# A change to a kernel

A Trainium2 kernel in Tile for eight cores. Each change is traced through the code before it is run; then its result is given, and at the end why.

## The inputs

From the reference program:

~~~python
kernel_name = 'mk_adj_preln_d2_adj_r2_7ee320'
~~~

The reference program's inputs, by name, type and shape, before any split over the cores:

~~~text
x: bfloat16 [8192, 128]
adj: bfloat16 [8192, 8192]
L0_gnn_W: bfloat16 [128, 128]
L0_gnn_b: bfloat16 [128]
L1_gnn_gcn_w: bfloat16 [128, 128]
L1_gnn_gcn_b: bfloat16 [128]
L1_gnn_ln_g: bfloat16 [128]
L1_gnn_ln_b: bfloat16 [128]
L1_gnn_w_in: bfloat16 [128, 512]
L1_gnn_conv_w: bfloat16 [256, 4]
L1_gnn_conv_b: bfloat16 [256]
L1_gnn_w_xp: bfloat16 [256, 40]
L1_gnn_w_dt: bfloat16 [8, 256]
L1_gnn_b_dt: bfloat16 [256]
L1_gnn_A_log: bfloat16 [256, 16]
L1_gnn_D_skip: bfloat16 [256]
L1_gnn_w_out: bfloat16 [256, 128]
~~~

## The kernel

This version passes the check below.

~~~python
from collections import deque
import numpy as np
import concourse.bass as bass
import concourse.tile as tile
from concourse import mybir
from concourse.masks import make_identity
BF = mybir.dt.bfloat16
F32 = mybir.dt.float32
AF = mybir.ActivationFunctionType
ALU = mybir.AluOpType
PSUM = bass.MemoryType.PSUM
def input_shard_spec():
    return {}
def kernel(tc, ins, outs):
    nc = tc.nc
    V, S, G, T = nc.vector, nc.scalar, nc.gpsimd, nc.tensor
    x, adj, out = ins["x"], ins["adj"], outs[0]
    W0, b0 = ins["L0_gnn_W"], ins["L0_gnn_b"]
    gcn_w, gcn_b = ins["L1_gnn_gcn_w"], ins["L1_gnn_gcn_b"]
    ln_g, ln_b = ins["L1_gnn_ln_g"], ins["L1_gnn_ln_b"]
    w_in, conv_w, conv_b = ins["L1_gnn_w_in"], ins["L1_gnn_conv_w"], ins["L1_gnn_conv_b"]
    w_xp, w_dt, b_dt = ins["L1_gnn_w_xp"], ins["L1_gnn_w_dt"], ins["L1_gnn_b_dt"]
    A_log, D_skip, w_out = ins["L1_gnn_A_log"], ins["L1_gnn_D_skip"], ins["L1_gnn_w_out"]
    S.preload_act_table_set("natural_log_exp_and_others")
    pid = nc.sync.partition_id()
    waves = [[0], [1], [2, 3], [4, 5], [6, 7]]
    pairs = [[0, 1], [2, 3], [4, 5], [6, 7]]
    NW = len(waves)
    wof = {b: (w, j) for w, bl in enumerate(waves) for j, b in enumerate(bl)}
    NB = [len(bl) for bl in waves]
    rv = [nc.dram_tensor(f"rv{b}", [4, 16, 8, 128], BF, kind="Internal") for b in range(8)]
    bcr = [nc.dram_tensor(f"bcr{b}", [32, 8, 128], BF, kind="Internal") for b in range(8)]
    oall = [nc.dram_tensor(f"oall{b}", [8, 128, 128], BF, kind="Internal") for b in range(8)]
    mask_c = nc.inline_tensor(np.array([[0.0]] + [[1.0]] * 7, np.float32))
    per = tc.alloc_tile_pool(name="per", bufs=1)
    big = tc.alloc_tile_pool(name="big", bufs=1)
    BB = 64 * 128 * 2
    adjT = [big.tile([128, 64, NB[w] * 128], BF, name=f"adjT{w}", offset=waves[w][0] * BB) for w in range(NW)]
    haloT = per.tile([128, 64, 24], BF, name="haloT")
    h2all = per.tile([128, 8, 1024], BF, name="h2all")
    x1 = per.tile([128, 8, 128], F32, name="x1")
    ident = per.tile([128, 128], BF, name="ident")
    identf = per.tile([128, 128], F32, name="identf")
    yr = [per.tile([128, 2, 128], BF, name=f"yr{b}") for b in range(8)]
    drecv = [y[0:8, :, :].rearrange("p h t -> p (h t)").bitcast(F32) for y in yr]
    epsc = per.tile([128, 2], F32, name="epsc")
    WT = per.tile([128, 128], BF, name="WT")
    gw = per.tile([128, 128], BF, name="gw")
    b0bc = per.tile([128, 128], BF, name="b0bc")
    Wk = per.tile([128, 4, 256], BF, name="Wk")
    wz = per.tile([128, 256], BF, name="wz")
    wbc = per.tile([128, 2, 32], BF, name="wbc")
    wo = per.tile([128, 2, 128], BF, name="wo")
    vec = per.tile([128, 14], F32, name="vec")
    vb = per.tile([128, 9], BF, name="vb")
    Asc = per.tile([128, 4], F32, name="Asc")
    mask = per.tile([128, 1], F32, name="mask")
    selY = per.tile([128, 32], BF, name="selY")
    Cm = per.tile([128, 128], BF, name="Cm")
    J1 = per.tile([128, 128], BF, name="J1")
    dinv_own = per.tile([128, 8], F32, name="dinv_own")
    dinv = per.tile([128, 8, 8], F32, name="dinv")
    rr = per.tile([128, 8], F32, name="rr")
    h3h = per.tile([128, 24], BF, name="h3h")
    W2 = per.tile([128, 2, 256], BF, name="W2")
    mb = per.tile([128, 1], F32, name="mb")
    SO = 7 * BB
    wnat = big.tile([128, 128], BF, name="wnat", offset=SO)
    wxc = big.tile([128, 256], BF, name="wxc", offset=SO + 256)
    cwb = big.tile([128, 1024], BF, name="cwb", offset=SO + 768)
    wxp = big.tile([128, 2, 40], BF, name="wxp", offset=SO + 3072)
    wdt = big.tile([8, 256], BF, name="wdt", offset=SO + 3328)
    wxT = big.tile([8, 2, 128], BF, name="wxT", offset=SO + 3840)
    av = big.tile([128, 4], BF, name="av", offset=SO + 2816)
    ae = big.tile([128, 4], F32, name="ae", offset=SO + 2848)
    gb, gv, bv = vec[:, 0:1], vec[:, 1:2], vec[:, 2:3]
    cb, ncb, zb, nzb, bdt, Dk = vec[:, 3:5], vec[:, 5:7], vec[:, 7:9], vec[:, 9:11], vec[:, 11:13], vb[:, 5:7]
    hp = tc.alloc_tile_pool(name="hp", bufs=1)
    hall = hp.tile([128, 8, 1024], BF, name="hall")
    xo = hp.tile([128, 8, 128], BF, name="xo")
    h0 = hp.tile([128, 8, 128], BF, name="h0")
    shared = [hall[:], h2all[:]] + [y[:] for y in yr]
    shared += [t[:, :, :, :] for t in rv] + [t[:, :, :] for t in bcr] + [t[:, :, :] for t in oall]
    with tc.collective(replica_groups=[list(range(8))], shared_outs=shared, sems=16 + 4 * 8) as cc, tc.manual_schedule():
        sems = list(cc.sems)
        make_identity(nc, ident[:])
        make_identity(nc, identf[:])
        V.memset(epsc[:, 0:1], 1e-5)
        V.memset(epsc[:, 1:2], 1e-9)
        V.memset(J1[:], 1.0 / 128)
        G.tensor_tensor(Cm[:], ident[:], J1[:], op=ALU.subtract)
        idv = ident[:].rearrange("p (g d) -> p g d", g=4)
        G.tensor_add(selY[:], idv[:, 0, :], idv[:, 1, :])
        G.tensor_add(selY[:], selY[:], idv[:, 2, :])
        G.tensor_add(selY[:], selY[:], idv[:, 3, :])
        with tc.tile_pool(name="warm", bufs=1, space=PSUM) as wps:
            wt_ = wps.tile([128, 128], BF, name="wt_")
            for _ in range(40):
                T.transpose(wt_[:], ident[:], ident[:])
        def rstd(dst, src, eps):
            S.activation(dst, src, AF.Ln, bias=epsc[:, 0:1] if eps == 1e-5 else epsc[:, 1:2])
            S.activation(dst, dst, AF.Exp, scale=-0.5)
        lp = tc.alloc_tile_pool(name="ln0", bufs=1)
        xv = x[:, :].rearrange("(b c p) m -> c p b m", c=8, p=128)
        nc.sync.dma_start(out=xo[:], in_=xv[bass.ds(pid, 1)].rearrange("c p b m -> (c p) b m"))
        def layer0_norm():
            st = lp.tile([128, 8, 6], F32, name="st")
            mv = lp.tile([128, 8, 2], F32, name="mv")
            for b in range(8):
                V.bn_stats(out=st[:, b, :], in_=xo[:, b, :])
            for b in range(8):
                V.bn_aggr(out=mv[:, b, :], in_=st[:, b, :])
            for b in range(8):
                V.tensor_scalar(h0[:, b, :], xo[:, b, :], mv[:, b, 0:1], 0.0, op0=ALU.subtract, op1=ALU.max)
            S.activation(rr[:], mv[:, :, 1], AF.Ln, bias=epsc[:, 0:1])
            S.activation(rr[:], rr[:], AF.Copy, scale=-0.5)
        def send_h0(p):
            sl = slice(p * 256, p * 256 + 256)
            sm_ = sems[0] if p == 0 else sems[12 + p]
            inc = cc.remote_dma_broadcast_einops(hall[:, :, sl], h0[:, 2 * p:2 * p + 2, :].rearrange("p b f -> p (b f)"),
                                                 remote_sem=sm_, repeat="R p c -> S p R c")
            cc.wait_inc(sm_, inc, acquire=[hall[:, :, sl]])
        Av = A_log[:, :].rearrange("(h s p) (g i) -> s h g p i", h=2, s=8, g=4)
        small = deque([
            (wnat[:], W0[:, :]),
            (cwb[:], conv_w[:, :].rearrange("c k -> (c k)").unsqueeze(0).to_broadcast([128, 1024])),
            (wxc[:], w_in[:, 0:256]),
            (wxp[:], w_xp[:, :].rearrange("(h p) c -> p h c", h=2)),
            (wdt[:], w_dt[:, :]),
            (vb[:, 2:3], ln_b[:].unsqueeze(1)),
            (wz[:], w_in[:, 256:512]),
            (vb[:, 3:5], conv_b[:].rearrange("(h p) -> p h", h=2)),
            (vb[:, 0:1], gcn_b[:].unsqueeze(1)),
            (vb[:, 1:2], ln_g[:].unsqueeze(1)),
            (vb[:, 7:9], b_dt[:].rearrange("(h p) -> p h", h=2)),
        ] + [(av[g * 32 + h * 16:g * 32 + h * 16 + 16, :], Av[bass.ds(pid, 1), h, g, :, :].rearrange("s p i -> (s p) i"))
             for g in range(4) for h in range(2)] + [
            (mask[:], mask_c[bass.ds(pid, 1), :].to_broadcast([128, 1])),
            (b0bc[:], b0[:].unsqueeze(0).to_broadcast([128, 128])),
            (gw[:], gcn_w[:, :]),
            (vb[:, 5:7], D_skip[:].rearrange("(h p) -> p h", h=2)),
            (wo[:], w_out[:, :].rearrange("(h p) c -> p h c", h=2)),
        ])
        def load_small():
            if small:
                o, i = small.popleft()
                nc.sync.dma_start(out=o, in_=i)
        def setup_compute(ps, ps2):
            T.transpose(ps[:, 0:64].bitcast(BF), wnat[:], ident[:])
            for h in range(2):
                T.transpose(ps2[0:8, h * 64:h * 64 + 64].bitcast(BF), wxp[:, h, 0:8], ident[:])
            V.tensor_copy(WT[:], ps[:, 0:64].bitcast(BF))
            V.tensor_copy(wxT[:].rearrange("p h c -> p (h c)"), ps2[0:8, 0:128].bitcast(BF))
            cwv = cwb[:].rearrange("p (c k) -> p k c", k=4)
            for k in range(4):
                G.tensor_tensor(Wk[:, k, :], wxc[:], cwv[:, k, :], op=ALU.mult)
            for h in range(2):
                for w in range(2):
                    G.tensor_copy(wbc[:, h, :].rearrange("p (g w i) -> p w g i", g=4, w=2)[:, w, :, :],
                                  wxp[:, h, 8 + 16 * w:24 + 16 * w].rearrange("p (g i) -> p g i", g=4))
        def setup_w2(ps, h, j):
            T.matmul(ps[:, 0:128], lhsT=wxT[:, h, :], rhs=wdt[:, j * 128:(j + 1) * 128], start=True, stop=True)
            V.tensor_copy(W2[:, h, j * 128:(j + 1) * 128], ps[:, 0:128])
        def setup_vec():
            G.tensor_copy(vec[:, 0:3], vb[:, 0:3])
            G.tensor_copy(bdt, vb[:, 7:9])
            S.activation(ae[:], av[:], AF.Exp)
            V.tensor_scalar(Asc[:], ae[:], -1.0, 0.0, op0=ALU.mult, op1=ALU.add)
            V.tensor_scalar(mb[:], mask[:], -1.0, bv, op0=ALU.add, op1=ALU.mult)
        def setup_bias(ps):
            lb = vb[:, 2:3]
            for h in range(2):
                for tap in range(4):
                    T.matmul(ps[:, h:h + 1], lhsT=Wk[:, tap, h * 128:(h + 1) * 128], rhs=lb, start=(tap == 0), stop=(tap == 3))
            for h in range(2):
                T.matmul(ps[:, 2 + h:3 + h], lhsT=wz[:, h * 128:(h + 1) * 128], rhs=lb, start=True, stop=True)
            V.tensor_tensor(cb, ps[:, 0:2], vb[:, 3:5], op=ALU.add)
            V.tensor_copy(zb, ps[:, 2:4])
            V.tensor_scalar(ncb, cb, -1.0, 0.0, op0=ALU.mult, op1=ALU.add)
            V.tensor_scalar(nzb, zb, -1.0, 0.0, op0=ALU.mult, op1=ALU.add)
        adv = adj[:, :].rearrange("(b c p) m -> c b p m", c=8, p=128)
        adh = adj[:, :].rearrange("(a q) m -> a q m", q=128)
        acc0 = tc.alloc_tile_pool(name="acc0", bufs=1, space=PSUM)
        a0 = acc0.tile([128, 8, 128], F32, name="a0")
        npool = tc.alloc_tile_pool(name="nat", bufs=5)
        sm = tc.alloc_tile_pool(name="sm", bufs=2)
        tps = tc.alloc_tile_pool(name="tp", bufs=2, space=PSUM)
        dps = tc.alloc_tile_pool(name="dps", bufs=2, space=PSUM)
        def hblk(c, b):
            return hall[:, c, b * 128:(b + 1) * 128]
        def arhs(q, b):
            w, j = wof[b]
            return adjT[w][:, q, j * 128:(j + 1) * 128]
        started = set()
        def mm0(s, p):
            bank = p // 4
            first = bank not in started
            started.add(bank)
            for c in range(8):
                T.matmul(a0[:, p, :], lhsT=hblk(c, s), rhs=arhs(s * 8 + c, p), start=first and c == 0,
                         stop=(s == 7 and c == 7), skip_group_check=True)
        pend = deque()
        def drain(n):
            while pend and n > 0:
                mm0(*pend.popleft())
                n -= 1
        dps_t = {}
        dsums = {}
        def load(b, kc):
            nt = npool.tile([128, 2048], BF, name="nt")
            cs = slice(kc * 2048, kc * 2048 + 2048)
            nc.sync.dma_start(out=nt[:], in_=adv[bass.ds(pid, 1), b, :, cs].rearrange("a p m -> (a p) m"))
            return nt
        hnat = big.tile([24, 8192], BF, name="hnat", offset=6 * BB)
        def load_halo():
            nc.sync.dma_start(out=hnat[0:3, :], in_=adh[bass.ds((pid + 63) % 64, 1), 125:128, :].rearrange("a p m -> (a p) m"))
            nc.sync.dma_start(out=hnat[3:24, :], in_=adh[bass.ds(pid + 7, 7, step=8), 125:128, :])
        jkA = h2all[:, 0:2, :].rearrange("p c f -> p (c f)")
        jkD = h2all[:, 2:4, :].rearrange("p c f -> p (c f)")
        def degree(b, kc, nt):
            if kc == 0:
                dsums[b] = sm.tile([128, 5], F32, name="dp")
            dp = dsums[b]
            if kc == 3:
                V.tensor_scalar(jkD[:, 0:1280], nt[:, 0:1280], 1.0, 0.0, op0=ALU.mult, op1=ALU.add, accum_out=dp[:, 3:4])
                S.activation(jkA[:, 0:768], nt[:, 1280:2048], AF.Copy, accum_out=dp[:, 4:5])
            elif kc == 0:
                fd = h2all[:, 4 + b % 2, :]
                G.tensor_tensor(fd, nt[:, 0:1024], nt[:, 1024:2048], op=ALU.add)
            else:
                S.activation(jkA, nt[:], AF.Copy, accum_out=dp[:, kc:kc + 1])
            if kc == 1:
                S.activation(jkA[:, 0:1024], h2all[:, 4 + b % 2, :], AF.Copy, accum_out=dp[:, 0:1])
        pts = {}
        def transp(b, kc, nt):
            pt = tps.tile([128, 16, 128], BF, name="pt")
            pts[b, kc] = pt
            rows = 128 if b < 8 else 24
            for c in range(16):
                o = c * 128 + (kc * 2048 if b == 8 else 0)
                T.transpose(pt[:, c, 0:rows], nt[0:rows, o:o + 128], ident[0:rows, 0:rows])
        def evac(b, kc):
            pt = pts.pop((b, kc))
            qs = slice(kc * 16, kc * 16 + 16)
            if b < 8:
                w, j = wof[b]
                V.tensor_copy(adjT[w][:, qs, j * 128:(j + 1) * 128], pt[:])
            else:
                V.tensor_copy(haloT[:, qs, :], pt[:, :, 0:24])
        def sum_d(b):
            dsum = sm.tile([128, 1], F32, name="dsum")
            V.tensor_reduce(out=dsum[:], in_=dsums[b][:], op=ALU.add, axis=mybir.AxisListType.X)
            S.activation(dsum[:], dsum[:], AF.Ln, bias=epsc[:, 1:2])
            rss[b] = sm.tile([128, 1], F32, name="rs")
            S.activation(rss[b][:], dsum[:], AF.Exp, scale=-0.5, bias=rr[:, b:b + 1])
            S.activation(dinv_own[:, b:b + 1], dsum[:], AF.Exp, scale=-0.5)
        rss = {}
        def send_d(b):
            dr = dps.tile([128, 136], F32, name="dr")
            dps_t[b] = dr
            T.matmul(dr[0:1, 0:128], lhsT=rss[b][:], rhs=identf[:], start=True, stop=True)
            dsend = sm.tile([1, 128], F32, name="dsend")
            V.tensor_copy(dsend[:], dr[0:1, 0:128])
            inc = cc.remote_dma_broadcast_einops(drecv[b], dsend[:], remote_sem=sems[1 + b],
                                                 repeat="R p c -> S (R p) c")
            cc.wait_inc(sems[1 + b], inc, acquire=[drecv[b]])
        def recv_d(b):
            dr = dps_t[b]
            T.transpose(dr[:, 128:136], drecv[b], identf[0:8, 0:8])
            V.tensor_copy(dinv[:, b, :], dr[:, 128:136])
            if b == 7:
                for c in range(8):
                    V.tensor_scalar(hblk(c, b), hblk(c, b), dinv[:, b, c:c + 1], 0.0, op0=ALU.mult, op1=ALU.add)
            else:
                hb = hall[:, :, b * 128:(b + 1) * 128]
                G.tensor_tensor(hb, hb, dinv[:, b, :].unsqueeze(2).to_broadcast([128, 8, 128]), op=ALU.mult)
        known, loaded = [], []
        def know(b):
            known.append(b)
            for p in loaded:
                pend.append((b, p))
        def have(b):
            loaded.append(b)
            for k in known:
                pend.append((k, b))
        nts = {}
        order = [(b, kc) for b in range(8) for kc in range(4)]
        nload = 0
        def load_upto(n):
            nonlocal nload
            while nload < min(n, 32):
                nts[order[nload]] = load(*order[nload])
                nload += 1
        load_upto(4)
        layer0_norm()
        send_h0(0)
        load_halo()
        for t, (b, kc) in enumerate(order):
            load_upto(t + 1)
            nt = nts.pop((b, kc))
            degree(b, kc, nt)
            if kc == 3:
                sum_d(b)
            transp(b, kc, nt)
            if kc == 0 and b > 0:
                send_d(b - 1)
            drain(1 + (t % 2 if t < 28 else 1))
            evac(b, kc)
            if kc == 2 and b > 0:
                recv_d(b - 1)
            if kc == 3:
                have(b)
                if b > 0:
                    know(b - 1)
            if kc == 2 and b in (0, 2, 4):
                send_h0(b // 2 + 1)
            load_upto(t + 5)
            load_small()
            if t == 3:
                for k2 in range(4):
                    transp(8, k2, hnat)
                    evac(8, k2)
            if (b, kc) == (2, 3):
                setup_compute(dps.tile([128, 136], F32, name="dr"), dps.tile([128, 136], F32, name="dr"))
            if 12 <= t < 16:
                setup_w2(dps.tile([128, 136], F32, name="dr"), (t - 12) // 2, t % 2)
            if (b, kc) == (4, 2):
                setup_bias(dps.tile([128, 136], F32, name="dr"))
            if (b, kc) == (5, 2):
                setup_vec()
        while small:
            load_small()
        rest = sorted(pend, key=lambda sp: sp[1] // 4)
        pend.clear()
        pend.extend(rest)
        drain(1)
        send_d(7)
        drain(8)
        recv_d(7)
        drain(len([1 for sp in pend if sp[1] < 4]))
        st = lp.tile([128, 8, 6], F32, name="st1")
        mv = lp.tile([128, 8, 2], F32, name="mv1")
        h2 = h0
        for hf in range(2):
            drain(100 if hf else 0)
            for p in range(4 * hf, 4 * hf + 4):
                mm0(7, p)
            s0 = sm.tile([128, 4, 128], BF, name="s0")
            S.activation(s0[:], a0[:, 4 * hf:4 * hf + 4, :], AF.Copy)
            if hf == 0:
                s0a = s0
        for hf, s0 in ((0, s0a), (1, s0)):
            po = tps.tile([128, 4, 128], F32, name="po", tag="pt")
            for i in range(4):
                T.matmul(po[:, i, :], lhsT=s0[:, i, :], rhs=WT[:], start=True, stop=True)
            for i in range(4):
                b = hf * 4 + i
                tmp = sm.tile([128, 128], F32, name="tmp")
                V.scalar_tensor_tensor(tmp[:], po[:, i, :], dinv_own[:, b:b + 1], b0bc[:], op0=ALU.mult, op1=ALU.add)
                V.scalar_tensor_tensor(x1[:, b, :], tmp[:], 0.0, xo[:, b, :], op0=ALU.max, op1=ALU.add)
                V.bn_stats(out=st[:, b, :], in_=x1[:, b, :])
                V.bn_aggr(out=mv[:, b, :], in_=st[:, b, :])
                if i % 2 == 1:
                    pr = slice(b - 1, b + 1)
                    rstd(mv[:, pr, 1], mv[:, pr, 1], 1e-5)
                    for c in (b - 1, b):
                        V.tensor_scalar(h2[:, c, :], x1[:, c, :], mv[:, c, 0:1], 0.0, op0=ALU.subtract, op1=ALU.max)
                        S.activation(h2[:, c, :], h2[:, c, :], AF.Copy, scale=mv[:, c, 1:2])
                    p = b // 2
                    sl = slice(p * 256, p * 256 + 256)
                    inc = cc.remote_dma_broadcast_einops(h2all[:, :, sl], h2[:, b - 1:b + 1, :].rearrange("p b f -> p (b f)"),
                                                         remote_sem=sems[9 + p], repeat="R p c -> S p R c")
                    cc.wait_inc(sems[9 + p], inc, acquire=[h2all[:, :, sl]])
        for pool in (dps, tps, sm, npool, acc0, lp, hp):
            pool.release()
        fr = tc.alloc_tile_pool(name="fr", bufs=1)
        keep = tc.alloc_tile_pool(name="keep", bufs=1)
        sc = tc.alloc_tile_pool(name="sc", bufs=2)
        ps = tc.alloc_tile_pool(name="ps1", bufs=1, space=PSUM)
        uD, sz = {}, {}
        def front(w):
            bl, nb_ = waves[w], NB[w]
            n = nb_ * 128
            m = n + 24 if w == 0 else n
            a1 = ps.tile([128, 256], F32, name="a1")
            if w == 0:
                a1h = ps.tile([128, 256], F32, name="a1h", tag="H", bufs=2)
            for q in range(64):
                b, c = q // 8, q % 8
                T.matmul(a1[:, 0:n], lhsT=h2all[:, c, b * 128:(b + 1) * 128], rhs=adjT[w][:, q, :],
                         start=(q == 0), stop=(q == 63))
                if w == 0:
                    T.matmul(a1h[:, 0:24], lhsT=h2all[:, c, b * 128:(b + 1) * 128], rhs=haloT[:, q, :],
                             start=(q == 0), stop=(q == 63))
                if w >= 2 and q % 16 == 15 and q < 63:
                    yield
            yield
            s1 = fr.tile([128, 256], BF, name="s1")
            S.activation(s1[:, 0:n], a1[:, 0:n], AF.Copy)
            if w == 0:
                S.activation(s1[:, n:m], a1h[:, 0:24], AF.Copy)
            hps = ps.tile([128, 256], F32, name="hps", tag="H", bufs=2)
            T.matmul(hps[:, 0:m], lhsT=gw[:], rhs=s1[:, 0:m], start=True, stop=True)
            hr = fr.tile([128, 256], BF, name="hr")
            S.activation(hr[:, 0:m], hps[:, 0:m], AF.Relu, bias=gb)
            cen = ps.tile([128, 256], F32, name="cen", tag="H", bufs=2)
            T.matmul(cen[:, 0:m], lhsT=Cm[:], rhs=hr[:, 0:m], start=True, stop=True)
            sq = fr.tile([128, 256], BF, name="sq")
            S.activation(sq[:, 0:m], cen[:, 0:m], AF.Square)
            var = ps.tile([128, 256], F32, name="var", tag="H", bufs=2)
            T.matmul(var[:, 0:m], lhsT=J1[:], rhs=sq[:, 0:m], start=True, stop=True)
            rs = fr.tile([128, 256], F32, name="rs")
            rstd(rs[:, 0:m], var[:, 0:m], 1e-5)
            yield
            h3 = fr.tile([128, 2, 131], BF, name="h3")
            V.scalar_tensor_tensor(h3[:, 0:nb_, 3:131], cen[:, 0:n].rearrange("p (j t) -> p j t", t=128), gv,
                                   rs[:, 0:n].rearrange("p (j t) -> p j t", t=128), op0=ALU.mult, op1=ALU.mult)
            if w == 0:
                V.scalar_tensor_tensor(h3h[:], cen[:, n:m], gv, rs[:, n:m], op0=ALU.mult, op1=ALU.mult)
                V.tensor_scalar(h3h[:, 0:3], h3h[:, 0:3], mask[:, 0:1], mb[:, 0:1], op0=ALU.mult, op1=ALU.add)
            V.tensor_copy(h3[:, 0:nb_, 0:3], h3h[:, bl[0] * 3:bl[0] * 3 + nb_ * 3].rearrange("p (j r) -> p j r", r=3))
            xc = ps.tile([128, 2, 2, 128], F32, name="xc")
            zp = ps.tile([128, 2, 2, 128], F32, name="zp")
            for h in range(2):
                for j in range(nb_):
                    for tap in range(4):
                        T.matmul(xc[:, h, j, :], lhsT=Wk[:, tap, h * 128:(h + 1) * 128], rhs=h3[:, j, tap:tap + 128],
                                 start=(tap == 0), stop=(tap == 3))
            e1 = fr.tile([128, 2, 2, 128], F32, name="e1")
            e1v = e1[:, :, 0:nb_, :]
            for h in range(2):
                S.activation(e1[:, h, 0:nb_, :], xc[:, h, 0:nb_, :], AF.Exp, scale=-1.0, bias=ncb[:, h:h + 1])
            S.activation(e1v, e1v, AF.Ln, bias=1.0)
            S.activation(e1v, e1v, AF.Exp, scale=-1.0)
            for h in range(2):
                T.matmul(zp[:, h, 0:nb_, :], lhsT=wz[:, h * 128:(h + 1) * 128], rhs=h3[:, 0:nb_, 3:131], start=True, stop=True)
            yield
            u = fr.tile([128, 2, 2, 128], BF, name="u")
            for h in range(2):
                V.scalar_tensor_tensor(u[:, h, 0:nb_, :], xc[:, h, 0:nb_, :], cb[:, h:h + 1], e1[:, h, 0:nb_, :],
                                       op0=ALU.add, op1=ALU.mult)
            dtp = ps.tile([128, 2, 256], F32, name="dtp", tag="D")
            for j in range(2):
                for h in range(2):
                    T.matmul(dtp[:, j, 0:n], lhsT=W2[:, h, j * 128:(j + 1) * 128], rhs=u[:, h, 0:nb_, :], start=(h == 0), stop=(h == 1))
            dbc = ps.tile([32, 256], F32, name="dbc", tag="H", bufs=2)
            for h in range(2):
                T.matmul(dbc[:, 0:n], lhsT=wbc[:, h, :], rhs=u[:, h, 0:nb_, :], start=(h == 0), stop=(h == 1))
            ab = fr.tile([128, 2, 256], F32, name="ab")
            rl = fr.tile([128, 2, 256], F32, name="rl", tag="e1")
            for h in range(2):
                S.activation(ab[:, h, 0:n], dtp[:, h, 0:n], AF.Abs, bias=bdt[:, h:h + 1])
            S.activation(ab[:, :, 0:n], ab[:, :, 0:n], AF.Exp, scale=-1.0)
            S.activation(ab[:, :, 0:n], ab[:, :, 0:n], AF.Ln, bias=1.0)
            bcs = fr.tile([32, 2, 128], BF, name="bcs")
            S.activation(bcs[:, 0:nb_, :], dbc[:, 0:n].rearrange("p (j t) -> p j t", t=128), AF.Copy)
            for j, b in enumerate(bl):
                sm_ = sems[17 + 4 * b]
                inc = cc.remote_dma_broadcast_einops(bcr[b][:, :, :], bcs[:, j, :], remote_sem=sm_, repeat="R p t -> S p R t")
                cc.wait_inc(sm_, inc, acquire=[bcr[b][:, :, :]])
            yield
            for h in range(2):
                V.tensor_scalar(rl[:, h, 0:n], dtp[:, h, 0:n], bdt[:, h:h + 1], 0.0, op0=ALU.add, op1=ALU.max)
            dtw = fr.tile([128, 4, 2, 128], BF, name="dtw")
            V.tensor_tensor(dtw[:, 0:2, 0:nb_, :], ab[:, :, 0:n].rearrange("p h (j t) -> p h j t", t=128),
                            rl[:, :, 0:n].rearrange("p h (j t) -> p h j t", t=128), op=ALU.add)
            V.tensor_tensor(dtw[:, 2:4, 0:nb_, :], dtw[:, 0:2, 0:nb_, :], u[:, :, 0:nb_, :], op=ALU.mult)
            for j, b in enumerate(bl):
                sm_ = sems[16 + 4 * b]
                inc = cc.remote_dma_broadcast_einops(rv[b][:, :, :, :], dtw[:, :, j, :], remote_sem=sm_,
                                                     rearrange="R (S p) q t -> S q p R t", sizes=dict(p=16))
                cc.wait_inc(sm_, inc, acquire=[rv[b][:, :, :, :]])
            e2 = fr.tile([128, 2, 2, 128], F32, name="e2", tag="e1")
            e2v = e2[:, :, 0:nb_, :]
            for h in range(2):
                S.activation(e2[:, h, 0:nb_, :], zp[:, h, 0:nb_, :], AF.Exp, scale=-1.0, bias=nzb[:, h:h + 1])
            S.activation(e2v, e2v, AF.Ln, bias=1.0)
            S.activation(e2v, e2v, AF.Exp, scale=-1.0)
            yield
            uD[w] = keep.tile([128, 2, nb_, 128], BF, name=f"uD{w}")
            sz[w] = keep.tile([128, 2, nb_, 128], BF, name=f"sz{w}")
            for h in range(2):
                V.scalar_tensor_tensor(sz[w][:, h, :, :], zp[:, h, 0:nb_, :], zb[:, h:h + 1], e2[:, h, 0:nb_, :],
                                       op0=ALU.add, op1=ALU.mult)
            for h in range(2):
                G.tensor_tensor(uD[w][:, h, :, :], u[:, h, 0:nb_, :], Dk[:, h:h + 1].unsqueeze(2).to_broadcast([128, nb_, 128]), op=ALU.mult)
            yield
        hst, blk, ats, hcs, bbs, yps, ysbs, ops, obs = {}, {}, {}, {}, {}, {}, {}, {}, {}
        def scan_load(b):
            rvv = rv[b][:, :, :, :].rearrange("(x h) p r t -> (h p) x (r t)", x=2)
            bcv = bcr[b][:, :, :].rearrange("(g w i) r t -> g w i (r t)", w=2, g=4)
            dwt = sc.tile([128, 2, 1024], BF, name="dwt")
            BC = big.tile([128, 2, 4, 1024], BF, name=f"BC{b}", offset=(b % 2) * 2 * BB)
            for g in range(4):
                nc.sync.dma_start(out=dwt[g * 32:g * 32 + 32, :, :], in_=rvv)
            for wq in range(2):
                for g in range(4):
                    nc.sync.dma_start(out=BC[g * 32:g * 32 + 32, wq, :, :],
                                      in_=bcv[g, wq].unsqueeze(0).to_broadcast([32, 4, 1024]))
            blk[b] = (dwt, BC)
        def step_exp(n):
            b, i = n // 4, n % 4
            ats[n] = big.tile([128, 1024], F32, name=f"a{n}", offset=BB + (n % 3) * 4096)
            S.activation(ats[n][:], blk[b][0][:, 0, :], AF.Exp, scale=Asc[:, i:i + 1])
        def on_pool(n):
            return n % 2 == 1 and n >= 4
        def step_bb(n):
            b, i = n // 4, n % 4
            if on_pool(n):
                bbs[n] = big.tile([128, 1024], BF, name=f"bb{n}", offset=BB + 12288 + (n // 2 % 2) * 2048)
            else:
                bbs[n] = sc.tile([128, 1024], BF, name="bb", bufs=1)
            (G if on_pool(n) else V).tensor_tensor(bbs[n][:], blk[b][0][:, 1, :], blk[b][1][:, 0, i, :], op=ALU.mult)
        def step_scan(n):
            b, i = n // 4, n % 4
            if b % 2 == 0:
                h_ = sc.tile([128, 1024], BF, name=f"h{i}", bufs=1)
            else:
                h_ = big.tile([128, 1024], BF, name=f"hb{n}", offset=3 * BB + i * 2048)
            init = 0.0 if b == 0 else hst[n - 4][:, 1023:1024]
            V.tensor_tensor_scan(h_[:], ats[n][:], bbs[n][:], init, op0=ALU.mult, op1=ALU.add)
            hst[n] = h_
        def step_hc(n):
            b, i = n // 4, n % 4
            hcs[n] = sc.tile([128, 1024], BF, name="hc", bufs=3)
            G.tensor_tensor(hcs[n][:], hst[n][:], blk[b][1][:, 1, i, :], op=ALU.mult)
        def step_y(n):
            b, i = n // 4, n % 4
            if i == 0:
                yps[b] = ps.tile([32, 2, 512], F32, name="yp")
            for q in range(2):
                T.matmul(yps[b][:, q, :], lhsT=selY[:], rhs=hcs[n][:, q * 512:(q + 1) * 512], start=(i == 0), stop=(i == 3))
        def y_out(b):
            ysb = big.tile([32, 8, 128], BF, name=f"ysb{b}", offset=3 * BB + 8192 + (b % 2) * 2048)
            S.activation(ysb[:].rearrange("p r t -> p (r t)"), yps[b][:].rearrange("p q t -> p (q t)"), AF.Copy)
            sm_ = sems[18 + 4 * b]
            inc = cc.remote_dma_broadcast_einops(yr[b][:], ysb[:], remote_sem=sm_,
                                                 rearrange="R (h p) S t -> S (R p) h t", sizes=dict(h=2))
            cc.wait_inc(sm_, inc, acquire=[yr[b][:]])
        def tail_a(b):
            w, j = wof[b]
            gt = fr.tile([128, 2, 128], BF, name="gt")
            V.tensor_tensor(gt[:], yr[b][:], uD[w][:, :, j, :], op=ALU.add)
            V.tensor_tensor(gt[:], gt[:], sz[w][:, :, j, :], op=ALU.mult)
            ops[b] = ps.tile([128, 128], F32, name="op", tag="H", bufs=2)
            for h in range(2):
                T.matmul(ops[b][:], lhsT=gt[:, h, :], rhs=wo[:, h, :], start=(h == 0), stop=(h == 1))
        def tail_b(b):
            ob = fr.tile([128, 128], BF, name="ob")
            V.tensor_tensor(ob[:], ops[b][:], x1[:, b, :], op=ALU.add)
            sm_ = sems[19 + 4 * b]
            inc = cc.remote_dma_broadcast_einops(oall[b][:, :, :], ob[:], remote_sem=sm_, repeat="R p f -> S R p f")
            cc.wait_inc(sm_, inc, acquire=[oall[b][:, :, :]])
        def store(b):
            nc.sync.dma_start(out=out[b * 1024:(b + 1) * 1024, :].rearrange("(p r) f -> p (r f)", p=128),
                              in_=oall[b][:, :, :].rearrange("r p c -> (r p c)").rearrange("(q z) -> q z", q=128))
        fronts = [front(w) for w in range(NW)]
        def stages(*ws):
            for w in ws:
                next(fronts[w], None)
        stages(0, 0, 0, 0)
        stages(1)
        stages(0)
        scan_load(0)
        stages(0)
        stages(1)
        stages(2, 2)
        step_exp(0)
        step_exp(1)
        stages(1)
        todo = deque([(1, 2), (1, 2), (1, 2), (2,), (2,), (2,), (2, 3)] + [(3,)] * 7 + [(3, 4)] + [(4,)] * 8)
        for n in range(36):
            b, i = n // 4, n % 4
            if n < 32:
                if n >= 2:
                    step_y(n - 2)
                if i == 0 and b >= 2:
                    tail_a(b - 2)
                if i == 1 and b >= 2:
                    tail_b(b - 2)
                if n + 2 < 32:
                    step_exp(n + 2)
                if n >= 1:
                    step_hc(n - 1)
                if n + 2 < 32 and on_pool(n + 2):
                    step_bb(n + 2)
                if not on_pool(n):
                    step_bb(n)
                step_scan(n)
                if todo:
                    stages(*todo.popleft())
                if i == 1 and b >= 1:
                    y_out(b - 1)
                if i == 1 and b < 7:
                    scan_load(b + 1)
                if i == 3 and b >= 2:
                    store(b - 2)
        step_hc(31)
        step_y(30)
        step_y(31)
        y_out(7)
        tail_a(6)
        tail_b(6)
        tail_a(7)
        tail_b(7)
        store(6)
        store(7)
        for pool in (ps, sc, keep, fr):
            pool.release()
    big.release()
    per.release()
~~~

## The check

Each version is built for the chip and then run in the instruction-level simulator with its race detector on. The run must end, and the outputs must be finite and agree with the reference within bounds. A version can fail by a data race, a semaphore race, a deadlock, NaN or inf, wrong values, a read of memory that it has not written, or a refusal by the build. The simulator fills memory that was never written with NaN and refuses most reads of bytes that still belong to an earlier tile. Tile gives a tile its slot at its first write; tiles of one tag take their slots in the order in which the code first writes them, while other ready work may be reordered; a deadlock over slots is found when the kernel is built.

## Change 1, to the kernel above

~~~diff
--- before.py
+++ after.py
@@ -145,15 +145,17 @@
             if small:
                 o, i = small.popleft()
                 nc.sync.dma_start(out=o, in_=i)
-        def setup_compute(ps, ps2):
+        def setup_wt(ps):
             T.transpose(ps[:, 0:64].bitcast(BF), wnat[:], ident[:])
+            V.tensor_copy(WT[:], ps[:, 0:64].bitcast(BF))
+        def setup_compute(ps2):
             for h in range(2):
                 T.transpose(ps2[0:8, h * 64:h * 64 + 64].bitcast(BF), wxp[:, h, 0:8], ident[:])
-            V.tensor_copy(WT[:], ps[:, 0:64].bitcast(BF))
             V.tensor_copy(wxT[:].rearrange("p h c -> p (h c)"), ps2[0:8, 0:128].bitcast(BF))
+        def setup_wk(k):
             cwv = cwb[:].rearrange("p (c k) -> p k c", k=4)
-            for k in range(4):
-                G.tensor_tensor(Wk[:, k, :], wxc[:], cwv[:, k, :], op=ALU.mult)
+            G.tensor_tensor(Wk[:, k, :], wxc[:], cwv[:, k, :], op=ALU.mult)
+        def setup_wbc():
             for h in range(2):
                 for w in range(2):
                     G.tensor_copy(wbc[:, h, :].rearrange("p (g w i) -> p w g i", g=4, w=2)[:, w, :, :],
@@ -162,8 +164,8 @@
             T.matmul(ps[:, 0:128], lhsT=wxT[:, h, :], rhs=wdt[:, j * 128:(j + 1) * 128], start=True, stop=True)
             V.tensor_copy(W2[:, h, j * 128:(j + 1) * 128], ps[:, 0:128])
         def setup_vec():
-            G.tensor_copy(vec[:, 0:3], vb[:, 0:3])
-            G.tensor_copy(bdt, vb[:, 7:9])
+            V.tensor_copy(vec[:, 0:3], vb[:, 0:3])
+            V.tensor_copy(bdt, vb[:, 7:9])
             S.activation(ae[:], av[:], AF.Exp)
             V.tensor_scalar(Asc[:], ae[:], -1.0, 0.0, op0=ALU.mult, op1=ALU.add)
             V.tensor_scalar(mb[:], mask[:], -1.0, bv, op0=ALU.add, op1=ALU.mult)
@@ -181,11 +183,14 @@
         adv = adj[:, :].rearrange("(b c p) m -> c b p m", c=8, p=128)
         adh = adj[:, :].rearrange("(a q) m -> a q m", q=128)
         acc0 = tc.alloc_tile_pool(name="acc0", bufs=1, space=PSUM)
-        a0 = acc0.tile([128, 8, 128], F32, name="a0")
+        a0A = acc0.tile([128, 4, 128], F32, name="a0A")
+        a0B = acc0.tile([128, 2, 128], F32, name="a0B")
+        a0C = acc0.tile([128, 2, 128], F32, name="a0C")
+        a0 = [a0A[:, 0:2, :], a0A[:, 2:4, :], a0B[:], a0C[:]]
         npool = tc.alloc_tile_pool(name="nat", bufs=5)
         sm = tc.alloc_tile_pool(name="sm", bufs=2)
         tps = tc.alloc_tile_pool(name="tp", bufs=2, space=PSUM)
-        dps = tc.alloc_tile_pool(name="dps", bufs=2, space=PSUM)
+        dps = tc.alloc_tile_pool(name="dps", bufs=1, space=PSUM)
         def hblk(c, b):
             return hall[:, c, b * 128:(b + 1) * 128]
         def arhs(q, b):
@@ -193,18 +198,17 @@
             return adjT[w][:, q, j * 128:(j + 1) * 128]
         started = set()
         def mm0(s, p):
-            bank = p // 4
+            bank = (0, 0, 0, 0, 1, 1, 2, 2)[p]
             first = bank not in started
             started.add(bank)
             for c in range(8):
-                T.matmul(a0[:, p, :], lhsT=hblk(c, s), rhs=arhs(s * 8 + c, p), start=first and c == 0,
+                T.matmul(a0[p // 2][:, p % 2, :], lhsT=hblk(c, s), rhs=arhs(s * 8 + c, p), start=first and c == 0,
                          stop=(s == 7 and c == 7), skip_group_check=True)
         pend = deque()
         def drain(n):
             while pend and n > 0:
                 mm0(*pend.popleft())
                 n -= 1
-        dps_t = {}
         dsums = {}
         def load(b, kc):
             nt = npool.tile([128, 2048], BF, name="nt")
@@ -257,7 +261,6 @@
         rss = {}
         def send_d(b):
             dr = dps.tile([128, 136], F32, name="dr")
-            dps_t[b] = dr
             T.matmul(dr[0:1, 0:128], lhsT=rss[b][:], rhs=identf[:], start=True, stop=True)
             dsend = sm.tile([1, 128], F32, name="dsend")
             V.tensor_copy(dsend[:], dr[0:1, 0:128])
@@ -265,7 +268,7 @@
                                                  repeat="R p c -> S (R p) c")
             cc.wait_inc(sems[1 + b], inc, acquire=[drecv[b]])
         def recv_d(b):
-            dr = dps_t[b]
+            dr = dps.tile([128, 136], F32, name="dr")
             T.transpose(dr[:, 128:136], drecv[b], identf[0:8, 0:8])
             V.tensor_copy(dinv[:, b, :], dr[:, 128:136])
             if b == 7:
@@ -316,67 +319,80 @@
                 send_h0(b // 2 + 1)
             load_upto(t + 5)
             load_small()
-            if t == 3:
-                for k2 in range(4):
-                    transp(8, k2, hnat)
-                    evac(8, k2)
-            if (b, kc) == (2, 3):
-                setup_compute(dps.tile([128, 136], F32, name="dr"), dps.tile([128, 136], F32, name="dr"))
-            if 12 <= t < 16:
-                setup_w2(dps.tile([128, 136], F32, name="dr"), (t - 12) // 2, t % 2)
-            if (b, kc) == (4, 2):
+            if 4 <= t < 8:
+                transp(8, t - 4, hnat)
+                evac(8, t - 4)
+            if t == 9:
+                setup_compute(dps.tile([128, 136], F32, name="dr"))
+            if t == 10:
+                setup_wt(dps.tile([128, 136], F32, name="dr"))
+            if t in (9, 13):
+                setup_wk(t // 4 * 2 - 4)
+                setup_wk(t // 4 * 2 - 3)
+            if t == 17:
+                setup_wbc()
+            if t in (13, 15, 17, 21):
+                setup_w2(dps.tile([128, 136], F32, name="dr"), int(t > 16), int(t in (15, 21)))
+            if t == 18:
                 setup_bias(dps.tile([128, 136], F32, name="dr"))
-            if (b, kc) == (5, 2):
+            if t == 23:
                 setup_vec()
         while small:
             load_small()
-        rest = sorted(pend, key=lambda sp: sp[1] // 4)
+        rest = sorted(pend, key=lambda sp: sp[1])
         pend.clear()
         pend.extend(rest)
         drain(1)
         send_d(7)
         drain(8)
         recv_d(7)
-        drain(len([1 for sp in pend if sp[1] < 4]))
         st = lp.tile([128, 8, 6], F32, name="st1")
         mv = lp.tile([128, 8, 2], F32, name="mv1")
         h2 = h0
-        for hf in range(2):
-            drain(100 if hf else 0)
-            for p in range(4 * hf, 4 * hf + 4):
-                mm0(7, p)
-            s0 = sm.tile([128, 4, 128], BF, name="s0")
-            S.activation(s0[:], a0[:, 4 * hf:4 * hf + 4, :], AF.Copy)
-            if hf == 0:
-                s0a = s0
-        for hf, s0 in ((0, s0a), (1, s0)):
-            po = tps.tile([128, 4, 128], F32, name="po", tag="pt")
-            for i in range(4):
+        def epi_copy(p):
+            s0 = sm.tile([128, 2, 128], BF, name="s0")
+            S.activation(s0[:], a0[p], AF.Copy)
+            return s0
+        def epi(p, s0):
+            bs = (2 * p, 2 * p + 1)
+            po = tps.tile([128, 2, 128], F32, name="po", tag="pt")
+            for i in range(2):
                 T.matmul(po[:, i, :], lhsT=s0[:, i, :], rhs=WT[:], start=True, stop=True)
-            for i in range(4):
-                b = hf * 4 + i
-                tmp = sm.tile([128, 128], F32, name="tmp")
-                V.scalar_tensor_tensor(tmp[:], po[:, i, :], dinv_own[:, b:b + 1], b0bc[:], op0=ALU.mult, op1=ALU.add)
-                V.scalar_tensor_tensor(x1[:, b, :], tmp[:], 0.0, xo[:, b, :], op0=ALU.max, op1=ALU.add)
+            tmp = sm.tile([128, 2, 128], F32, name="tmp")
+            for i, b in enumerate(bs):
+                V.scalar_tensor_tensor(tmp[:, i, :], po[:, i, :], dinv_own[:, b:b + 1], b0bc[:], op0=ALU.mult, op1=ALU.add)
+            for i, b in enumerate(bs):
+                V.scalar_tensor_tensor(x1[:, b, :], tmp[:, i, :], 0.0, xo[:, b, :], op0=ALU.max, op1=ALU.add)
+            for b in bs:
                 V.bn_stats(out=st[:, b, :], in_=x1[:, b, :])
+            for b in bs:
                 V.bn_aggr(out=mv[:, b, :], in_=st[:, b, :])
-                if i % 2 == 1:
-                    pr = slice(b - 1, b + 1)
-                    rstd(mv[:, pr, 1], mv[:, pr, 1], 1e-5)
-                    for c in (b - 1, b):
-                        V.tensor_scalar(h2[:, c, :], x1[:, c, :], mv[:, c, 0:1], 0.0, op0=ALU.subtract, op1=ALU.max)
-                        S.activation(h2[:, c, :], h2[:, c, :], AF.Copy, scale=mv[:, c, 1:2])
-                    p = b // 2
-                    sl = slice(p * 256, p * 256 + 256)
-                    inc = cc.remote_dma_broadcast_einops(h2all[:, :, sl], h2[:, b - 1:b + 1, :].rearrange("p b f -> p (b f)"),
-                                                         remote_sem=sems[9 + p], repeat="R p c -> S p R c")
-                    cc.wait_inc(sems[9 + p], inc, acquire=[h2all[:, :, sl]])
+            pr = slice(2 * p, 2 * p + 2)
+            rstd(mv[:, pr, 1], mv[:, pr, 1], 1e-5)
+            for b in bs:
+                V.tensor_scalar(h2[:, b, :], x1[:, b, :], mv[:, b, 0:1], 0.0, op0=ALU.subtract, op1=ALU.max)
+            for b in bs:
+                S.activation(h2[:, b, :], h2[:, b, :], AF.Copy, scale=mv[:, b, 1:2])
+            sl = slice(p * 256, p * 256 + 256)
+            inc = cc.remote_dma_broadcast_einops(h2all[:, :, sl], h2[:, pr, :].rearrange("p b f -> p (b f)"),
+                                                 remote_sem=sems[9 + p], repeat="R p c -> S p R c")
+            cc.wait_inc(sems[9 + p], inc, acquire=[h2all[:, :, sl]])
+        prev = None
+        for p in range(4):
+            drain(len([1 for sp in pend if sp[1] < 2 * p + 2]))
+            mm0(7, 2 * p)
+            mm0(7, 2 * p + 1)
+            cur = epi_copy(p)
+            if prev is not None:
+                epi(p - 1, prev)
+            prev = cur
+        epi(3, prev)
         for pool in (dps, tps, sm, npool, acc0, lp, hp):
             pool.release()
-        fr = tc.alloc_tile_pool(name="fr", bufs=1)
-        keep = tc.alloc_tile_pool(name="keep", bufs=1)
-        sc = tc.alloc_tile_pool(name="sc", bufs=2)
-        ps = tc.alloc_tile_pool(name="ps1", bufs=1, space=PSUM)
+        fr = tc.alloc_tile_pool(name="fr", bufs=1, reuse_waits="tile")
+        keep = tc.alloc_tile_pool(name="keep", bufs=1, reuse_waits="tile")
+        sc = tc.alloc_tile_pool(name="sc", bufs=2, reuse_waits="tile")
+        ps = tc.alloc_tile_pool(name="ps1", bufs=1, space=PSUM, reuse_waits="tile")
         uD, sz = {}, {}
         def front(w):
             bl, nb_ = waves[w], NB[w]
~~~

### Trace

1. Diff by hunks.
   - `setup_compute` splits into `setup_wt`, `setup_compute(ps2)`, `setup_wk(k)` and `setup_wbc`. It touches `wnat`, `wxp`, `cwb`, `wxc`, `wxT`, `WT`, `Wk` and `wbc`.
   - `setup_vec`: two copies into `vec` move from G to V.
   - `a0` becomes `a0A`, `a0B`, `a0C` plus a list of four pair views; `dps` goes to `bufs=1`.
   - `mm0`: new bank map and new destination indexing; `dps_t` is removed.
   - `recv_d` takes its own `dr` tile.
   - Loop: halo transposes move to t=4..7, and setup calls to t=9,10,13,15,17,18,21,23.
   - Tail: `rest` is sorted by p, and four pair epilogues (`epi_copy`, `epi`) replace two halves; `s0`, `tmp` and `po` change shape.
   - Four later pools gain `reuse_waits="tile"`.

2. PSUM space. The Trainium skill's PSUM page gives 8 banks of 2 KiB per partition. `a0A` is 4·128·4 = 2048 B, one bank. `a0B` and `a0C` are 1024 B each, padded to one bank each. `pt` is 16·128·2 = 4096 B, two banks, times 2 bufs = 4. `dps` is one. 3+4+1 = 8, which fits exactly. The later `ps1` keeps its shapes: a1 1, H 2, xc 1, zp 1, D 1, yp 2 = 8.

3. Do the accumulation flags still work with the map `(0,0,0,0,1,1,2,2)[p]`? The first `mm0` in each bank sets `start` at c=0, clearing that bank's bits. Every later matmul lands on clear bits (overwrite) or its own set bits (add). p=0..3 index `a0[p // 2]`, giving two halves of `a0A`; p=4,5 give `a0B`; p=6,7 give `a0C`. Map and destinations agree, and `started` follows program order on T. No second start occurs inside a bank.

4. Is bank `a0A` read while other columns are still being accumulated? `epi_copy(0)` has S read `a0A[:, 0:2]`, and the following `mm0(7, 2)` and `mm0(7, 3)` have T write `a0A[:, 2:4]`, the same bank. Both are slices of one tensor, and Tile serialises same-bank pairs of two engines within a tensor. T therefore holds until S finishes, and S holds until the earlier T writes finish. Columns 2:4 keep their bits and data across the read, so the later adds continue. The hardware allows a synchronised read in the middle of a group, and the `mm0` matmuls carry `skip_group_check=True`.

5. One `dr` slot: can it cycle? Middle trip b=2. At t=8 `send_d(1)` writes `dr[0:1, 0:128]`, and V copies it to `dsend`. At t=9 `setup_compute` takes the slot after that copy. At t=10 `recv_d(1)` takes it, then `setup_wt`. Each tile is T write then V read, complete before the next is named. `recv_d` waits for remote rows on `sems[1 + b]`, but each core's own send is issued two trips earlier and needs nothing from that wait. The new `recv_d` tile reads only 128:136, the columns its transpose writes. After the loop `send_d(7)` precedes `recv_d(7)` likewise. No cycle exists.

6. Small loads. `load_small()` pops one entry per trip before the setup calls, so entry t is issued at trip t. t=9: `wxp` is entry 3, `wxc` 2, `cwb` 1. t=10: `wnat` is 0. t=13: `wdt` is 4, and `wxT` was written at t=9. t=18: `vb[:, 2:3]` 5, `wz` 6, `vb[:, 3:5]` 7. t=23: `av` 11–18, `mask` 19, `vb[:, 7:9]` 10, `vb[:, 0:2]` 8 and 9. Every read has its writer.

7. Index arithmetic. `setup_wk(t // 4 * 2 - 4)` at t=9 is 2·2−4 = 0, then 1; at t=13 it is 3·2−4 = 2, then 3. All of `Wk` is written before `setup_bias` at t=18. `setup_w2` runs with (h,j): 13→(0,0), 15→(0,1), 17→(1,0), 21→(1,1). All four quarters of `W2` are covered.

8. Does the later scratch use meet `adjT4`? That tile spans 6·BB to 8·BB and is first written by `evac(6, 0)` at t=24. `hnat` at 6·BB is last read at t=7. `wxT` and `wdt` are last read at t=21, `wbc`'s source `wxp` at t=17, `av` and `ae` at t=23. All precede t=24 in the code, and the slot's releases depend on all their accessors. `haloT` gets k2 = 0..3 at t=4..7, reading `hnat` columns up to 3·2048+2048 = 8192. The overlay closes.

9. V in `setup_vec`: bf16 to fp32 SBUF copies are legal, and `bv` and `bdt` are written before `mb` and the `front` stages. `cb` and `zb`, from t=18, occupy columns 3:5 and 7:9, disjoint from 0:3 and 11:13.

10. Tail order. `rest` sorted by p makes `len([... sp[1] < 2 * p + 2])` count a prefix, even after `drain(1)` and `drain(8)`. For p=0 it finds blocks 0 and 1 already drained, then runs `mm0(7, 0)` and `mm0(7, 1)`. For p=3 it empties `pend`. Source 6 was entered by `know(6)` at t=31 and source 7 by the explicit `mm0(7, …)` calls, so each block receives all eight sources.

11. Slots in `sm`. At p=2, `epi_copy(2)` needs the slot of `s0` 0, whose readers in `epi(0)` were issued at p=1. Two live tiles fit two bufs. `po` takes `pt` slots after the earlier evacuations. `tmp` grows by 512 B per buf and `s0` shrinks by 512 B, so the sum is unchanged. S runs copy(p) and then the rstd of p−1; T runs mm(p), then po of p−1. No engine order is circular.

12. `h2all` is junk space for `degree` while peers may now send pair 0 earlier. A peer's send needs its `mm0(7, 0)`, hence `hblk(c, 7)` scaled after `drecv[7]` arrived from all cores. This core's row comes from `sum_d(7)`, which reads every `dp` column made by the junk-writing instructions. The `fd` reads feed `dp[:, 0:1]`. The junk is finished before any peer can write there.

13. `reuse_waits="tile"`: its definition is not printed. By its wording, new tiles wait on the old tiles they overlap. `hall`'s incoming writes are acquired through `cc.wait_inc` before the matmuls read them, and the `h2` send is an accessor of `h0`. The printed lines show no byte escaping a per-tile wait; a residual risk sits here.

14. Weighing: no fault found. The riskiest new access is the S read of `a0A[:, 0:2]` beside T writes to `a0A[:, 2:4]`, closed by both lying in the one tensor `a0A`, which Tile orders by bank. The forecast is a pass, with the unseen pool option as the main doubt.

Verdict before the run: it passes the check (chance of passing: 85 in 100).

### Result

The version passed the check.

## Why change 1 passed

A near version deadlocked:

~~~text
concourse.bass_interp.DeadlockException: Deadlock detected!
Tile adjT4_108 (needed by I-1211, InstTensorCopy from kernel.py::251) is waiting for a slot of tag 'offset=98304 bytes=32768 bufs=1 align_bytes=32' of pool 'big' (bufs=1); live tiles on the bytes of that tag's free slots: av_149.
Tile pt_1256 (needed by I-1257, InstMatmult from kernel.py::245) is waiting for a slot of tag 'pt' (without tag= or offset=, a tile's tag is its name) of pool 'tp' (bufs=2); all of that tag's slots are held by pt_1180, pt_1216.
[cut]
~~~

From that version to this one:

~~~diff
--- before.py
+++ after.py
@@ -332,9 +332,9 @@
             if t == 17:
                 setup_wbc()
-            if t >= 12 and kc == 1 and t < 28:
-                setup_w2(dps.tile([128, 136], F32, name="dr"), (b - 3) // 2, (b - 3) % 2)
+            if t in (13, 15, 17, 21):
+                setup_w2(dps.tile([128, 136], F32, name="dr"), int(t > 16), int(t in (15, 21)))
             if t == 18:
                 setup_bias(dps.tile([128, 136], F32, name="dr"))
-            if t == 29:
+            if t == 23:
                 setup_vec()
         while small:
~~~

The most breakable place is the scratch laid under `adjT[4]`. That tile starts at 6·BB = 98304 and holds 32768 bytes, up to 131072. `av` sits at `SO + 2816` = 117504, inside it. `evac(6, 0)` makes the first write of `adjT[4]` at t=24, and that write needs every scratch tile there released. The last reader of `av` is `S.activation(ae[:], av[:], AF.Exp)` in `setup_vec`. `if t == 23:` puts it one trip before that write; the kernel before the change had it at (5, 2), t=22.

The near version ran `setup_vec` at t=29. Its message has `adjT4_108`, needed by I-1211, waiting on bytes held by live `av_149`, and `pt_1256` waiting because `pt_1180` and `pt_1216` hold both `pt` slots. Taken in code order, Vector stops at that evacuation and the transposes stop for want of a `pt` slot. The Scalar read of `av` at t=29 stands behind the activations of `sum_d(6)` at t=27, which need the `dsum` that Vector has yet to reduce, so it is never placed.

That version also had a `setup_w2` at t=25, reading `wxT` and `wdt` after t=24. The message names only `av_149`; whether the t=25 call alone deadlocks is not run. Here its last call is t=21.

That a tile waits for live tiles on its bytes comes from the message; that a deadlock over slots is found when the kernel is built is stated under the check.

On a chip. No chip run of this version is shown, and a pass in the simulator leaves that open.

The trace in hindsight. Step 8 decided it: it set the last reads of `hnat`, `wxp`, `wxT`, `wdt`, `av` and `ae` (t=7, 17, 21, 21, 23, 23) against the first write of `adjT4` at t=24, exactly the order the near version broke. Recounted, the PSUM sum of eight banks, the load positions, the `setup_wk` and `setup_w2` indices and the `sm` sizes hold. Step 13 rested on a guess from the wording of `reuse_waits="tile"`, whose definition is left out; the pass settles that doubt for the simulator only. Step 14 named the read of `a0A` as riskiest, whereas the overlay was the place a near version failed.

To carry over. When setup work is moved later among loop trips and its inputs lie in scratch bytes that a later tile overlays, compare the trip of each scratch tile's last read with the trip of the overlaying tile's first write.
